# A change to a kernel

A Trainium2 kernel in Tile for eight cores. Each change is traced through the code before it is run; then its result is given, and at the end why.

## The inputs

From the reference program:

~~~python
kernel_name = 'mk_macaron_d1_jaxref_r8_359144'
~~~

The reference program's inputs, by name, type and shape, before any split over the cores:

~~~text
L0_attn_x: bfloat16 [2, 1024, 128]
L0_attn_Wq: bfloat16 [16, 128, 64]
L0_attn_Wk: bfloat16 [16, 128, 64]
L0_attn_Wv: bfloat16 [16, 128, 64]
L0_attn_Wo: bfloat16 [1024, 128]
L0_attn_gamma: bfloat16 [128]
L0_attn_beta: bfloat16 [128]
L0_ffn_shared_w1: bfloat16 [512, 128]
L0_ffn_shared_b1: bfloat16 [512]
L0_ffn_shared_w2: bfloat16 [128, 512]
L0_ffn_shared_b2: bfloat16 [128]
L0_ffn_router_w: bfloat16 [8, 128]
L0_ffn_router_b: bfloat16 [8]
L0_ffn_spec_w1: bfloat16 [8, 512, 128]
L0_ffn_spec_b1: bfloat16 [8, 512]
L0_ffn_spec_w2: bfloat16 [8, 128, 512]
L0_ffn_spec_b2: bfloat16 [8, 128]
~~~

## The kernel

This version passes the check below.

~~~python
from contextlib import ExitStack
from concourse import mybir, bass
F32 = mybir.dt.float32
BF = mybir.dt.bfloat16
U32 = mybir.dt.uint32
AF = mybir.ActivationFunctionType
OP = mybir.AluOpType
ENG = mybir.EngineType
GROUPS = [list(range(8))]
ALL = ("core_a", "core_b", "hbm")
def input_shard_spec():
    return {
        "L0_attn_x": (None, ALL, None),
        "L0_attn_Wq": (ALL, None, None),
        "L0_attn_Wk": (ALL, None, None),
        "L0_attn_Wv": (ALL, None, None),
        "L0_attn_Wo": (ALL, None),
    }
def kernel(tc, ins, outs):
    nc = tc.nc
    PS = bass.MemoryType.PSUM
    with (
        tc.tile_pool(name="const", bufs=1) as cp,
        tc.tile_pool(name="hbuf", bufs=4) as hp,
        tc.tile_pool(name="pbuf", bufs=4) as pp,
        tc.tile_pool(name="ps", bufs=2, space=PS) as ps_s,
        tc.tile_pool(name="pw", bufs=2, space=PS) as ps_w,
        tc.tile_pool(name="po", bufs=2, space=PS) as ps_o,
        tc.manual_schedule(engines={ENG.PE, ENG.Activation, ENG.DVE, ENG.Pool, ENG.SP}),
    ):
        Kernel(nc, tc, ins, outs, cp, hp, pp, ps_s, ps_w, ps_o).run()
class Kernel:
    def __init__(self, nc, tc, ins, outs, cp, hp, pp, ps_s, ps_w, ps_o):
        self.nc, self.tc, self.ins, self.out = nc, tc, ins, outs[0]
        self.cp, self.hp, self.pp, self.ps_s, self.ps_w, self.ps_o = cp, hp, pp, ps_s, ps_w, ps_o
        self.uid = 0
    def T(self, shape, dt, name):
        self.uid += 1
        return self.cp.tile(shape, dt, name=f"{name}_{self.uid}")
    def loads(self):
        nc, ins, T = self.nc, self.ins, self.T
        self.x0 = T([128, 2, 128], BF, "x0")
        nc.scalar.dma_start(out=self.x0[:], in_=ins["L0_attn_x"].rearrange("b p d -> p b d"))
        w1_s, w2_s = ins["L0_ffn_shared_w1"], ins["L0_ffn_shared_w2"]
        w1_e, w2_e = ins["L0_ffn_spec_w1"], ins["L0_ffn_spec_w2"]
        self.w1raw, self.w2 = [None] * 9, [None] * 9
        def tr1(lo, hi):
            t = T([128, (hi - lo) * 512], BF, "w1T")
            src = w1_s[:, :] if lo == 0 else w1_e[lo - 1 : hi - 1].rearrange("e f d -> (e f) d")
            nc.sync.dma_start_transpose(out=t[:], in_=src)
            for e in range(lo, hi):
                self.w1raw[e] = t[:, (e - lo) * 512 : (e - lo + 1) * 512]
        def tr2(lo, hi):
            t = T([128, 4, (hi - lo) * 128], BF, "w2T")
            src = w2_s[:, :] if lo == 0 else w2_e[lo - 1 : hi - 1].rearrange("e d f -> (e d) f")
            nc.sync.dma_start_transpose(out=t[:], in_=src)
            for e in range(lo, hi):
                self.w2[e] = t[:, :, (e - lo) * 128 : (e - lo + 1) * 128]
        self.w1p = T([128, 9, 512], BF, "w1p")
        self.rw = T([8, 128], BF, "rw")
        self.rb = T([8, 1], BF, "rb")
        self.zero = T([128, 512], BF, "zero")
        nc.vector.memset(self.zero[:], 0.0)
        self.b2 = T([128, 128], BF, "b2")
        nc.vector.memset(self.b2[:], 0.0)
        tr1(0, 1)
        nc.scalar.dma_start(out=self.rw[:], in_=ins["L0_ffn_router_w"][:, :])
        nc.scalar.dma_start(out=self.rb[:], in_=ins["L0_ffn_router_b"].rearrange("(e o) -> e o", o=1))
        tr2(0, 1)
        nc.gpsimd.dma_start(out=self.w1p[127:128, 0, :], in_=ins["L0_ffn_shared_b1"].rearrange("(o f) -> o f", o=1))
        nc.gpsimd.dma_start(out=self.w1p[127:128, 1:9, :], in_=ins["L0_ffn_spec_b1"].rearrange("(o e) f -> o e f", o=1))
        nc.gpsimd.dma_start(out=self.b2[0:8, :], in_=ins["L0_ffn_spec_b2"][:, :])
        nc.gpsimd.dma_start(out=self.b2[8:9, :], in_=ins["L0_ffn_shared_b2"].rearrange("(o d) -> o d", o=1))
        for lo, hi in ((1, 3), (3, 6), (6, 9)):
            tr1(lo, hi)
            tr2(lo, hi)
        self.wq, self.wk, self.wv = (T([128, 2, 64], BF, n) for n in ("wq", "wk", "wv"))
        self.wo = T([128, 128], BF, "wo")
        nc.sync.dma_start(out=self.wq[:], in_=ins["L0_attn_Wq"].rearrange("h d e -> d h e"))
        nc.sync.dma_start(out=self.wk[:], in_=ins["L0_attn_Wk"].rearrange("h d e -> d h e"))
        nc.sync.dma_start(out=self.wv[:], in_=ins["L0_attn_Wv"].rearrange("h d e -> d h e"))
        nc.sync.dma_start(out=self.wo[:], in_=ins["L0_attn_Wo"][:, :])
        self.gam, self.bet = T([128, 128], BF, "gam"), T([128, 128], BF, "bet")
        nc.sync.dma_start(out=self.gam[:], in_=ins["L0_attn_gamma"].rearrange("(o d) -> o d", o=1).to_broadcast([128, 128]))
        nc.sync.dma_start(out=self.bet[:], in_=ins["L0_attn_beta"].rearrange("(o d) -> o d", o=1).to_broadcast([128, 128]))
    def consts(self):
        nc, T = self.nc, self.T
        self.ident = T([128, 128], BF, "ident")
        nc.vector.memset(self.ident[:], 0.0)
        self.amat = T([128, 128], BF, "amat")
        nc.vector.memset(self.amat[:], 0.0)
        self.mhalf = T([128, 2], F32, "mhalf")
        nc.vector.memset(self.mhalf[:], -0.5)
        self.vaug = [T([128, 8, 2, 65], BF, f"vaug{b}") for b in range(2)]
        self.xnb = [T([128, 128], BF, f"xnb{b}") for b in range(2)]
        self.combp = [T([128, 128], BF, f"combp{b}") for b in range(2)]
        for b in range(2):
            nc.vector.memset(self.xnb[b][:, 127:128], 1.0)
            nc.vector.memset(self.combp[b][:], 0.0)
            nc.vector.memset(self.combp[b][:, 8:9], 1.0)
        i = self.ident[:]
        a = self.amat[:]
        nc.gpsimd.affine_select(out=a, in_=a, pattern=[[0, 128]], compare_op=OP.not_equal, fill=-1.0, base=-127, channel_multiplier=1)
        nc.gpsimd.affine_select(out=a, in_=a, pattern=[[-1, 128]], compare_op=OP.not_equal, fill=1.0, base=0, channel_multiplier=1)
        nc.gpsimd.affine_select(out=i, in_=i, pattern=[[-1, 128]], compare_op=OP.not_equal, fill=1.0, base=0, channel_multiplier=1)
        self.iota8 = T([128, 2, 2, 8], F32, "iota8")
        nc.gpsimd.iota(self.iota8[:], pattern=[[0, 4], [1, 8]], base=0, channel_multiplier=0, allow_small_or_imprecise_dtypes=True)
        for b in range(2):
            nc.gpsimd.memset(self.vaug[b][:, :, :, 64:65], 1.0)
        warm = T([128, 1], F32, "warm")
        nc.scalar.activation(warm[:], self.mhalf[:, 0:1], AF.Gelu_apprx_tanh)
    def router(self):
        nc, T = self.nc, self.T
        rwf, r127 = T([8, 128], F32, "rwf"), T([8, 1], F32, "r127")
        nc.vector.tensor_copy(r127[:], self.rw[:, 127:128])
        nc.vector.tensor_scalar(rwf[:], self.rw[:], r127[:], None, op0=OP.subtract)
        nc.vector.tensor_copy(rwf[:, 127:128], self.rb[:])
        rhl = T([8, 2, 128], BF, "rhl")
        nc.vector.tensor_copy(rhl[:, 0, :], rwf[:])
        nc.vector.tensor_tensor(rhl[:, 1, :], rwf[:], rhl[:, 0, :], op=OP.subtract)
        self.rhl = rhl
    def router_T(self):
        nc, T, rhl = self.nc, self.T, self.rhl
        prt = self.ps_w.tile([128, 2, 8], BF, name="prt", tag="w")
        for k in range(2):
            nc.tensor.transpose(prt[:, k, :], rhl[:, k, :], self.ident[0:8, 0:8])
        self.rT = T([128, 2, 8], BF, "rT")
        nc.vector.tensor_copy(self.rT[:], prt[:])
        nc.vector.tensor_scalar_mul(self.b2[0:8, :], self.b2[0:8, :], 2.0)
    def rstd(self, srcs, eps):
        nc, T = self.nc, self.T
        n = len(srcs)
        mv = T([128, n, 2], F32, "mv")
        for i, s in enumerate(srcs):
            st = T([128, 6], F32, "st")
            nc.vector.bn_stats(st[:], s)
            nc.vector.bn_aggr(mv[:, i, :], st[:])
        rs = T([128, n], F32, "rs")
        ve = T([128, n], F32, "ve")
        nc.vector.tensor_scalar_add(ve[:], mv[:, :, 1], eps)
        nc.gpsimd.tensor_tensor(rs[:], ve[:], self.mhalf[:, 0:n], op=OP.pow)
        return [(mv[:, i, 0:1], rs[:, i : i + 1]) for i in range(n)]
    def normal(self, out, src, m):
        self.nc.vector.tensor_scalar(out, src, m[0], m[1], op0=OP.subtract, op1=OP.mult)
    def transposed(self, src, out):
        pt = self.ps_w.tile([128, 128], BF, name="pt", tag="w")
        self.nc.tensor.transpose(pt[:], src, self.ident[:])
        self.nc.vector.tensor_copy(out, pt[:])
    def logits(self, xnT, n):
        nc, T = self.nc, self.T
        pl = self.ps_w.tile([128, n, 8], F32, name="pl", tag="w")
        m8, ix = T([128, n, 8], F32, "m8"), T([128, n, 8], U32, "ix")
        for i in range(n):
            for k in range(2):
                nc.tensor.matmul(pl[:, i, :], lhsT=xnT[:, i * 128 : (i + 1) * 128], rhs=self.rT[:, k, :], start=(k == 0), stop=(k == 1))
        lg = T([128, n, 8], F32, "lg")
        nc.vector.tensor_copy(lg[:], pl[:])
        for i in range(n):
            nc.vector.max(m8[:, i, :], lg[:, i, :])
            nc.vector.max_index(ix[:, i, :], m8[:, i, :], lg[:, i, :])
        ixf, df = T([128, n, 2], F32, "ixf"), T([128, n], F32, "df")
        nc.vector.tensor_tensor(df[:], m8[:, :, 0], m8[:, :, 1], op=OP.subtract)
        nc.vector.tensor_copy(ixf[:], ix[:, :, 0:2])
        eq = T([128, n, 2, 8], F32, "eq")
        wide = ixf[:].rearrange("p n (k o) -> p n k o", o=1).to_broadcast([128, n, 2, 8])
        nc.vector.tensor_tensor(eq[:], self.iota8[:, 0:n], wide, op=OP.is_equal)
        return df, eq
    def gate_weights(self, df, eq, n, halves, by_exp):
        nc, T = self.nc, self.T
        th, gw = T([128, n], F32, "th"), T([128, n, 2], F32, "gw")
        if by_exp:
            e1 = T([128, n], F32, "e1")
            nc.scalar.activation(th[:], df[:], AF.Exp, scale=-1.0)
            nc.vector.tensor_scalar(e1[:], th[:], 2.0, 2.0, op0=OP.mult, op1=OP.add)
            nc.vector.reciprocal(gw[:, :, 0], e1[:])
            nc.vector.tensor_tensor(gw[:, :, 1], gw[:, :, 0], th[:], op=OP.mult)
        else:
            nc.scalar.activation(th[:], df[:], AF.Tanh, scale=0.5)
            nc.vector.tensor_scalar(gw[:, :, 0], th[:], 0.25, 0.25, op0=OP.mult, op1=OP.add)
            nc.vector.tensor_scalar(gw[:, :, 1], th[:], -0.25, 0.25, op0=OP.mult, op1=OP.add)
        comb = T([128, n, 8], F32, "comb")
        cTs = {}
        wide = gw[:].rearrange("p n (k o) -> p n k o", o=1).to_broadcast([128, n, 2, 8])
        nc.vector.tensor_tensor(eq[:], eq[:], wide, op=OP.mult)
        nc.vector.tensor_tensor(comb[:], eq[:, :, 0, :], eq[:, :, 1, :], op=OP.add)
        for i, b in enumerate(halves):
            nc.gpsimd.tensor_copy(self.combp[b][:, 0:8], comb[:, i, :])
        return {b: comb[:, i, :] for i, b in enumerate(halves)}
    def gate_transposes(self, halves):
        nc = self.nc
        out = {}
        for b in halves:
            cT = self.T([128, 128], BF, "cT")
            self.transposed(self.combp[b][:], cT[:])
            out[b] = cT
        return out
    def warm(self, n):
        if n:
            pz = self.ps_s.tile([128, 512], F32, name="pz", tag="s")
            for _ in range(n):
                self.nc.tensor.matmul(pz[:], lhsT=self.zero[:, 0:128], rhs=self.zero[:], start=True, stop=True)
    def prep(self, e, on_act):
        nc = self.nc
        pw = self.ps_w.tile([128, 512], F32, name="pw", tag="w")
        nc.tensor.matmul(pw[:], lhsT=self.amat[:], rhs=self.w1raw[e], start=True, stop=True)
        if on_act:
            nc.scalar.copy(self.w1p[0:127, e, :], pw[0:127, :])
        else:
            nc.vector.tensor_copy(self.w1p[0:127, e, :], pw[0:127, :])
    def up(self, es, xnT, n):
        ph = self.ps_s.tile([128, 4 * len(es), n], F32, name="ph", tag="s")
        for k, e in enumerate(es):
            for c in range(4):
                self.nc.tensor.matmul(ph[:, 4 * k + c, :], lhsT=self.w1p[:, e, c * 128 : (c + 1) * 128], rhs=xnT, start=True, stop=True)
        return ph
    def gelu(self, ph, es, n):
        hb = self.hp.tile([128, 4 * len(es), n], BF, name="hb", tag="h")
        self.nc.scalar.activation(hb[:], ph[:], AF.Gelu_apprx_tanh)
        return hb
    def down(self, hb, es, halves, cT, comb, src, acc):
        nc = self.nc
        py = self.ps_o.tile([128, len(es), len(halves), 128], F32, name="py", tag="o")
        for k, e in enumerate(es):
            for i, b in enumerate(halves):
                for c in range(4):
                    nc.tensor.matmul(py[:, k, i, :], lhsT=hb[:, 4 * k + c, i * 128 : (i + 1) * 128], rhs=self.w2[e][:, c, :], start=(c == 0), stop=(c == 3 and e > 0))
                if e == 0:
                    nc.tensor.matmul(py[:, k, i, :], lhsT=cT[b][:], rhs=self.b2[:], start=False, stop=True)
        for k, e in enumerate(es):
            for i, b in enumerate(halves):
                if e == 0:
                    nc.vector.scalar_tensor_tensor(acc[b], py[:, k, i, :], 0.5, src[b], op0=OP.mult, op1=OP.add)
                else:
                    nc.vector.scalar_tensor_tensor(acc[b], py[:, k, i, :], comb[b][:, e - 1 : e], acc[b], op0=OP.mult, op1=OP.add)
    def ffn1(self, open_collective):
        T = self.T
        both = [0, 1]
        src = {b: self.x0[:, b, :] for b in both}
        xnT = T([128, 256], BF, "xnT1")
        self.warm(8)
        self.prep(0, True)
        self.warm(4)
        ms = self.rstd([src[0], src[1]], 1e-5)
        self.prep(1, True)
        self.router()
        for b in both:
            self.normal(self.xnb[b][:, 0:127], src[b][:, 0:127], ms[b])
        self.prep(2, True)
        self.router_T()
        for b in both:
            self.transposed(self.xnb[b][:], xnT[:, b * 128 : (b + 1) * 128])
        h = {}
        up = lambda e: self.up([e], xnT[:], 256)
        p0, p1 = up(0), up(1)
        df, eq = self.logits(xnT[:], 2)
        h[0] = self.gelu(p0, [0], 256)
        comb = self.gate_weights(df, eq, 2, both, False)
        self.cc = open_collective()
        h[1] = self.gelu(p1, [1], 256)
        acc = T([128, 2, 128], F32, "x1")
        self.x1 = {b: acc[:, b, :] for b in both}
        dn = lambda es, hv, hb: self.down(hb, es, hv, cT, comb, src, self.x1)
        self.prep(3, False)
        p2 = up(2)
        h[2] = self.gelu(p2, [2], 256)
        self.prep(4, False)
        cT = self.gate_transposes(both)
        dn([0], both, h[0])
        p = up(3)
        self.prep(5, False)
        dn([1], both, h[1])
        h[3] = self.gelu(p, [3], 256)
        p = up(4)
        dn([2], both, h[2])
        h[4] = self.gelu(p, [4], 256)
        self.prep(6, True)
        p = up(5)
        self.prep(7, False)
        dn([3], both, h[3])
        h[5] = self.gelu(p, [5], 256)
        pa = self.up([6, 7], xnT[:, 0:128], 128)
        self.prep(8, False)
        dn([4], both, h[4])
        ha = self.gelu(pa, [6, 7], 128)
        pb = self.up([8], xnT[:, 0:128], 128)
        hb = self.gelu(pb, [8], 128)
        dn([5], both, h[5])
        pc = self.up([6, 7], xnT[:, 128:256], 128)
        dn([6, 7], [0], ha)
        hc = self.gelu(pc, [6, 7], 128)
        pd = self.up([8], xnT[:, 128:256], 128)
        dn([8], [0], hb)
        hd = self.gelu(pd, [8], 128)
        self.ln2(0)
        dn([6, 7], [1], hc)
        self.ln2_send(0)
        dn([8], [1], hd)
        self.ln2(1)
        self.ln2_send(1)
        for b in both:
            self.x1b[b] = T([128, 128], F32, "x1b")
            self.nc.gpsimd.tensor_tensor(self.x1b[b][:], self.x1[b], self.bet[:], op=OP.add)
    def ln2(self, b):
        (m,) = self.rstd([self.x1[b]], 1e-5)
        self.xn2[b] = self.T([128, 128], BF, "xn2")
        self.normal(self.xn2[b][:], self.x1[b], m)
    def ln2_send(self, b):
        s = self.T([128, 128], BF, "xsend")
        self.transposed(self.xn2[b][:], s[:])
        n = self.cc.remote_dma_broadcast_einops(self.xa[b][:], s[:], remote_sem=self.cc.sems[b], repeat="R p f -> S p R f")
        self.cc.wait_inc(self.cc.sems[b], n, acquire=[self.xa[b][:]])
    def qkv(self, b, half, what, on_act=False):
        nc = self.nc
        xT = self.xa[b][:].rearrange("p r t -> p (r t)")
        sl = slice(half * 512, (half + 1) * 512)
        copy = nc.scalar.copy if on_act else nc.vector.tensor_copy
        if what in "qk":
            w, dst = (self.wq, self.qT[b]) if what == "q" else (self.wk, self.kT[b])
            pq = self.ps_w.tile([128, 512], F32, name="pq", tag="w")
            nc.tensor.matmul(pq[:], lhsT=w[:].rearrange("p h e -> p (h e)"), rhs=xT[:, sl], start=True, stop=True)
            copy(dst[:, sl], pq[:])
        else:
            pv = self.ps_w.tile([128, 4, 128], F32, name="pv", tag="w")
            for i in range(4):
                t0 = half * 4 + i
                nc.tensor.matmul(pv[:, i, :], lhsT=xT[:, t0 * 128 : (t0 + 1) * 128], rhs=self.wv[:].rearrange("p h e -> p (h e)"), start=True, stop=True)
            copy(self.vaug[b][:, half * 4 : half * 4 + 4, :, 0:64], pv[:].rearrange("p i (h e) -> p i h e", h=2))
    def scores(self, b, u):
        j, t0, t1 = u
        nc = self.nc
        js = slice(j * 128, (j + 1) * 128)
        s = self.ps_s.tile([128, 2, 512], F32, name="s", tag="s")
        for i in range(t0, t1):
            for h in range(2):
                hs = slice(h * 64, (h + 1) * 64)
                k = i - t0
                nc.tensor.matmul(s[:, h, k * 128 : (k + 1) * 128], lhsT=self.kT[b][hs, i * 128 : (i + 1) * 128], rhs=self.qT[b][hs, js], start=True, stop=True)
        return s
    def probs(self, u, s):
        j, t0, t1 = u
        nc, n = self.nc, t1 - t0
        p = self.pp.tile([128, 2, n * 128], BF, name="p", tag="P")
        nc.scalar.activation(p[:], s[:, :, 0 : n * 128], AF.Exp, scale=0.125)
        if t1 == j + 1:
            d = p[:, :, (n - 1) * 128 : n * 128]
            nc.gpsimd.affine_select(out=d, in_=d, pattern=[[0, 2], [1, 128]], compare_op=OP.is_ge, fill=0.0, base=0, channel_multiplier=-1)
        return p
    def av(self, b, u, p):
        j, t0, t1 = u
        nc = self.nc
        if j % 2 == 0 and t0 == 0:
            self.o = self.ps_o.tile([128, 2, 2, 65], F32, name="o", tag="o")
        for h in range(2):
            for i in range(t0, t1):
                k = i - t0
                nc.tensor.matmul(self.o[:, j % 2, h, :], lhsT=p[:, h, k * 128 : (k + 1) * 128], rhs=self.vaug[b][:, i, h, :], start=(j % 2 == 0 and h == 0 and i == 0), stop=(j % 2 == 1 and h == 1 and i == j))
    def norm(self, b, m):
        nc, o = self.nc, self.o
        rz = self.T([128, 2, 2], F32, "rz")
        nc.vector.reciprocal(rz[:], o[:, :, :, 64])
        ob = self.T([128, 2, 2, 64], BF, "ob")
        nc.vector.tensor_tensor(ob[:], o[:, :, :, 0:64], rz[:].rearrange("p a (h o) -> p a h o", o=1).to_broadcast([128, 2, 2, 64]), op=OP.mult)
        return ob
    def turn(self, ob):
        nc = self.nc
        pt = self.ps_w.tile([128, 2, 128], BF, name="pto", tag="w")
        for k in range(2):
            nc.tensor.transpose(pt[:, k, :], ob[:, k].rearrange("p h e -> p (h e)"), self.ident[:])
        oT = self.T([128, 2, 128], BF, "oT")
        nc.vector.tensor_copy(oT[:], pt[:])
        return oT
    def project(self, b, m, oT):
        nc = self.nc
        py = self.ps_w.tile([128, 2, 128], F32, name="pyo", tag="w")
        for k in range(2):
            nc.tensor.matmul(py[:, k, :], lhsT=oT[:, k, :], rhs=self.wo[:], start=True, stop=True)
        nc.vector.tensor_copy(self.ysend[b][:, 2 * m : 2 * m + 2, :], py[:])
    def send_y(self, b):
        n = self.cc.remote_dma_broadcast_einops(self.yr[b][:], self.ysend[b][:], remote_sem=self.cc.sems[2 + b], rearrange="R P S F -> S P R F")
        self.cc.wait_inc(self.cc.sems[2 + b], n, acquire=[self.yr[b][:]])
    def attention(self, b, fillers):
        units = []
        for j in range(8):
            units += [(j, 0, j + 1)] if j < 4 else [(j, 0, 4), (j, 4, j + 1)]
        n = len(units)
        S = {0: self.scores(b, units[0])}
        P = {}
        later = []
        for i in range(n + 1):
            if i < n:
                P[i] = self.probs(units[i], S[i])
            if i + 1 < n:
                S[i + 1] = self.scores(b, units[i + 1])
            for due in [x for x in later if x[0] <= i]:
                due[1]()
                later.remove(due)
            for f in fillers.get(i, []):
                f()
            if i >= 1:
                u = units[i - 1]
                self.av(b, u, P[i - 1])
                if u[0] % 2 == 1 and u[2] == u[0] + 1:
                    self.after_pair(b, u[0] // 2, i, later)
        return later
    def after_pair(self, b, m, i, later):
        ob = self.norm(b, m)
        cell = {}
        def one():
            cell["oT"] = self.turn(ob)
        def two():
            self.project(b, m, cell["oT"])
        later += [(i + 1, one), (i + 2, two)]
    def ysum(self, b):
        nc = self.nc
        py = self.ps_w.tile([128, 128], F32, name="pys", tag="w")
        for r in range(8):
            nc.tensor.matmul(py[:], lhsT=self.ident[:], rhs=self.yr[b][:, r, :], start=(r == 0), stop=(r == 7))
        y = self.T([128, 128], F32, "y")
        nc.vector.tensor_tensor(y[:], py[:], self.xn2[b][:], op=OP.add)
        return y
    def ln3(self, b, y):
        nc, T = self.nc, self.T
        (m,) = self.rstd([y[:]], 1e-3)
        yn = T([128, 128], F32, "yn")
        nc.vector.scalar_tensor_tensor(yn[:], y[:], m[0], self.gam[:], op0=OP.subtract, op1=OP.mult)
        self.x2[b] = T([128, 128], F32, "x2")
        nc.vector.scalar_tensor_tensor(self.x2[b][:], yn[:], m[1], self.x1b[b][:], op0=OP.mult, op1=OP.add)
    def ln4(self, b):
        (m,) = self.rstd([self.x2[b][:]], 1e-5)
        self.normal(self.xnb[b][:, 0:127], self.x2[b][:, 0:127], m)
    def ln4_T(self, b):
        self.xnT2[b] = self.T([128, 128], BF, "xnT2")
        self.transposed(self.xnb[b][:], self.xnT2[b][:])
    def finish(self, b):
        nc = self.nc
        osend = self.T([128, 128], BF, "osend")
        nc.vector.tensor_copy(osend[:], self.x3[b])
        n = self.cc.remote_dma_broadcast_einops(self.orec[b][:], osend[:], remote_sem=self.cc.sems[4 + b], repeat="R p f -> S p R f")
        self.cc.wait_inc(self.cc.sems[4 + b], n, acquire=[self.orec[b][:]])
        nc.sync.dma_start(out=self.out[b].rearrange("(r p) d -> p r d", p=128), in_=self.orec[b][:])
    EXPERTS = ([0, 1], [2, 3], [4, 5], [6, 7], [8])
    def run(self):
        T, tc = self.T, self.tc
        two = lambda shape, dt, name: [T(shape, dt, name + str(b)) for b in range(2)]
        self.xn2, self.x1b, self.x2, self.xnT2, self.x3 = ({} for _ in range(5))
        self.xa, self.yr, self.orec, self.ysend = (two([128, 8, 128], BF, n) for n in ("xa", "yr", "orec", "ysend"))
        self.qT, self.kT = two([128, 1024], BF, "qT"), two([128, 1024], BF, "kT")
        self.loads()
        self.consts()
        shared = [t[:] for t in self.xa + self.yr + self.orec]
        with ExitStack() as stack:
            self.ffn1(lambda: stack.enter_context(tc.collective(replica_groups=GROUPS, shared_outs=shared, sems=6)))
            for w, act in (("q", True), ("k", False), ("v", False)):
                self.qkv(0, 0, w, act)
            Q = lambda b, half, w: (lambda: self.qkv(b, half, w))
            later = self.attention(0, {0: [Q(0, 1, "q")], 1: [Q(0, 1, "k")], 2: [Q(0, 1, "v")], 6: [Q(1, 0, "q")], 8: [Q(1, 0, "k")], 10: [Q(1, 0, "v")]})
            st = {}
            def y0():
                st["y"] = self.ysum(0)
            def l3():
                self.ln3(0, st["y"])
            def lg():
                st["de"] = self.logits(self.xnT2[0][:], 1)
            def gw():
                st["comb"] = self.gate_weights(*st["de"], 1, [0], True)
            def gT():
                st["cT"] = self.gate_transposes([0])
            ends = [f for _, f in later]
            later = self.attention(
                1,
                {
                    0: [ends[0], Q(1, 1, "q")],
                    1: [ends[1], lambda: self.send_y(0), Q(1, 1, "k")],
                    2: [Q(1, 1, "v")],
                    5: [y0, l3],
                    6: [lambda: self.ln4(0)],
                    7: [lambda: self.ln4_T(0)],
                    8: [lg],
                    9: [gw],
                    11: [gT],
                },
            )
            comb, cT = st["comb"], st["cT"]
            es = self.EXPERTS
            xs = {0: self.x2[0][:]}
            self.x3[0] = T([128, 128], F32, "x3")[:]
            up = lambda b, k: self.up(es[k], self.xnT2[b][:], 128)
            ph = {0: up(0, 0)}
            later[0][1]()
            ph[1] = up(0, 1)
            later[1][1]()
            self.send_y(1)
            hb = {}
            for k in range(5):
                hb[k] = self.gelu(ph[k], es[k], 128)
                if k >= 1:
                    if k + 1 < 5:
                        ph[k + 1] = up(0, k + 1)
                    self.down(hb[k - 1], es[k - 1], [0], cT, comb, xs, self.x3)
            y1 = self.ysum(1)
            self.down(hb[4], es[4], [0], cT, comb, xs, self.x3)
            self.warm(8)
            self.ln3(1, y1)
            self.ln4(1)
            self.finish(0)
            self.ln4_T(1)
            xs[1] = self.x2[1][:]
            self.x3[1] = T([128, 128], F32, "x3")[:]
            ph = {0: up(1, 0)}
            df, eq = self.logits(self.xnT2[1][:], 1)
            ph[1] = up(1, 1)
            hb = {0: self.gelu(ph[0], es[0], 128)}
            comb = self.gate_weights(df, eq, 1, [1], False)
            cT = self.gate_transposes([1])
            for k in range(1, 5):
                hb[k] = self.gelu(ph[k], es[k], 128)
                if k + 1 < 5:
                    ph[k + 1] = up(1, k + 1)
                self.down(hb[k - 1], es[k - 1], [1], cT, comb, xs, self.x3)
            self.down(hb[4], es[4], [1], cT, comb, xs, self.x3)
            self.finish(1)
~~~

## The check

Each version is built for the chip and then run in the instruction-level simulator with its race detector on. The run must end, and the outputs must be finite and agree with the reference within bounds. A version can fail by a data race, a semaphore race, a deadlock, NaN or inf, wrong values, a read of memory that it has not written, or a refusal by the build. The simulator fills memory that was never written with NaN and refuses most reads of bytes that still belong to an earlier tile. Tile gives a tile its slot at its first write; tiles of one tag take their slots in the order in which the code first writes them, while other ready work may be reordered; a deadlock over slots is found when the kernel is built. The race detector takes semaphore waits and drains, with what follows from them, as order. Queue order serves between TensorE's matmuls and transposes, except in the row-tile case below; on another engine it does not order a compute instruction's write after an earlier compute instruction's read, whatever the distance. It also counts as data races, when nothing orders them, two engines on one PSUM bank and 32-partition quadrant, reads included; two matmuls from different row tiles of one tiling mode into one bank and quadrant; and two Pool instructions in which different Q7 cores both read or both write the same 16 partitions, the cores being counted from each operand's start partition. A wait on an engine's compute instruction covers its earlier compute instructions. Most reads of SBUF or PSUM bytes last written under another tensor's name are refused, padding included.

## Change 1, to the kernel above

~~~diff
--- before.py
+++ after.py
@@ -21,7 +21,7 @@
     PS = bass.MemoryType.PSUM
     with (
         tc.tile_pool(name="const", bufs=1) as cp,
-        tc.tile_pool(name="hbuf", bufs=4) as hp,
+        tc.tile_pool(name="hbuf", bufs=7) as hp,
         tc.tile_pool(name="pbuf", bufs=4) as pp,
         tc.tile_pool(name="ps", bufs=2, space=PS) as ps_s,
         tc.tile_pool(name="pw", bufs=2, space=PS) as ps_w,
@@ -66,14 +66,15 @@
         tr1(0, 1)
         nc.scalar.dma_start(out=self.rw[:], in_=ins["L0_ffn_router_w"][:, :])
         nc.scalar.dma_start(out=self.rb[:], in_=ins["L0_ffn_router_b"].rearrange("(e o) -> e o", o=1))
-        tr2(0, 1)
         nc.gpsimd.dma_start(out=self.w1p[127:128, 0, :], in_=ins["L0_ffn_shared_b1"].rearrange("(o f) -> o f", o=1))
         nc.gpsimd.dma_start(out=self.w1p[127:128, 1:9, :], in_=ins["L0_ffn_spec_b1"].rearrange("(o e) f -> o e f", o=1))
         nc.gpsimd.dma_start(out=self.b2[0:8, :], in_=ins["L0_ffn_spec_b2"][:, :])
         nc.gpsimd.dma_start(out=self.b2[8:9, :], in_=ins["L0_ffn_shared_b2"].rearrange("(o d) -> o d", o=1))
-        for lo, hi in ((1, 3), (3, 6), (6, 9)):
-            tr1(lo, hi)
-            tr2(lo, hi)
+        tr1(1, 5)
+        tr1(5, 9)
+        tr2(0, 1)
+        tr2(1, 5)
+        tr2(5, 9)
         self.wq, self.wk, self.wv = (T([128, 2, 64], BF, n) for n in ("wq", "wk", "wv"))
         self.wo = T([128, 128], BF, "wo")
         nc.sync.dma_start(out=self.wq[:], in_=ins["L0_attn_Wq"].rearrange("h d e -> d h e"))
@@ -233,73 +234,78 @@
                 else:
                     nc.vector.scalar_tensor_tensor(acc[b], py[:, k, i, :], comb[b][:, e - 1 : e], acc[b], op0=OP.mult, op1=OP.add)
     def ffn1(self, open_collective):
-        T = self.T
-        both = [0, 1]
-        src = {b: self.x0[:, b, :] for b in both}
-        xnT = T([128, 256], BF, "xnT1")
+        T, es = self.T, self.EXPERTS
+        src = {b: self.x0[:, b, :] for b in range(2)}
+        xnT = [T([128, 128], BF, "xnT1") for _ in range(2)]
+        up = lambda b, k: self.up(es[k], xnT[b][:], 128)
         self.warm(8)
         self.prep(0, True)
-        self.warm(4)
-        ms = self.rstd([src[0], src[1]], 1e-5)
-        self.prep(1, True)
-        self.router()
-        for b in both:
-            self.normal(self.xnb[b][:, 0:127], src[b][:, 0:127], ms[b])
-        self.prep(2, True)
+        self.warm(2)
+        for b in range(2):
+            (m,) = self.rstd([src[b]], 1e-5)
+            if b == 0:
+                self.router()
+            self.normal(self.xnb[b][:, 0:127], src[b][:, 0:127], m)
+            if b == 0:
+                self.transposed(self.xnb[b][:], xnT[b][:])
+                self.prep(1, True)
+        ph = {0: up(0, 0)}
+        self.prep(2, False)
+        self.prep(3, True)
+        h = {(0, 0): self.gelu(ph[0], es[0], 128)}
+        self.transposed(self.xnb[1][:], xnT[1][:])
+        ph[1] = up(0, 1)
         self.router_T()
-        for b in both:
-            self.transposed(self.xnb[b][:], xnT[:, b * 128 : (b + 1) * 128])
-        h = {}
-        up = lambda e: self.up([e], xnT[:], 256)
-        p0, p1 = up(0), up(1)
-        df, eq = self.logits(xnT[:], 2)
-        h[0] = self.gelu(p0, [0], 256)
-        comb = self.gate_weights(df, eq, 2, both, False)
+        self.prep(4, False)
+        self.prep(5, True)
+        h[0, 1] = self.gelu(ph[1], es[1], 128)
+        de = self.logits(xnT[0][:], 1)
+        ph[2] = up(0, 2)
+        self.prep(6, False)
+        self.prep(7, True)
+        h[0, 2] = self.gelu(ph[2], es[2], 128)
+        comb = self.gate_weights(*de, 1, [0], False)
+        ph[3] = up(0, 3)
+        self.prep(8, False)
+        h[0, 3] = self.gelu(ph[3], es[3], 128)
+        cT = self.gate_transposes([0])
+        de = self.logits(xnT[1][:], 1)
+        ph[4] = up(0, 4)
+        h[0, 4] = self.gelu(ph[4], es[4], 128)
+        comb.update(self.gate_weights(*de, 1, [1], False))
         self.cc = open_collective()
-        h[1] = self.gelu(p1, [1], 256)
         acc = T([128, 2, 128], F32, "x1")
-        self.x1 = {b: acc[:, b, :] for b in both}
-        dn = lambda es, hv, hb: self.down(hb, es, hv, cT, comb, src, self.x1)
-        self.prep(3, False)
-        p2 = up(2)
-        h[2] = self.gelu(p2, [2], 256)
-        self.prep(4, False)
-        cT = self.gate_transposes(both)
-        dn([0], both, h[0])
-        p = up(3)
-        self.prep(5, False)
-        dn([1], both, h[1])
-        h[3] = self.gelu(p, [3], 256)
-        p = up(4)
-        dn([2], both, h[2])
-        h[4] = self.gelu(p, [4], 256)
-        self.prep(6, True)
-        p = up(5)
-        self.prep(7, False)
-        dn([3], both, h[3])
-        h[5] = self.gelu(p, [5], 256)
-        pa = self.up([6, 7], xnT[:, 0:128], 128)
-        self.prep(8, False)
-        dn([4], both, h[4])
-        ha = self.gelu(pa, [6, 7], 128)
-        pb = self.up([8], xnT[:, 0:128], 128)
-        hb = self.gelu(pb, [8], 128)
-        dn([5], both, h[5])
-        pc = self.up([6, 7], xnT[:, 128:256], 128)
-        dn([6, 7], [0], ha)
-        hc = self.gelu(pc, [6, 7], 128)
-        pd = self.up([8], xnT[:, 128:256], 128)
-        dn([8], [0], hb)
-        hd = self.gelu(pd, [8], 128)
+        self.x1 = {b: acc[:, b, :] for b in range(2)}
+        dn = lambda b, k: self.down(h[b, k], es[k], [b], cT, comb, src, self.x1)
+        for k in range(5):
+            p = up(1, k)
+            if k == 1:
+                cT.update(self.gate_transposes([1]))
+            dn(0, k)
+            h[1, k] = self.gelu(p, es[k], 128)
         self.ln2(0)
-        dn([6, 7], [1], hc)
+        self.fold()
+        dn(1, 0)
+        dn(1, 1)
         self.ln2_send(0)
-        dn([8], [1], hd)
+        for k in (2, 3, 4):
+            dn(1, k)
         self.ln2(1)
-        self.ln2_send(1)
-        for b in both:
-            self.x1b[b] = T([128, 128], F32, "x1b")
-            self.nc.gpsimd.tensor_tensor(self.x1b[b][:], self.x1[b], self.bet[:], op=OP.add)
+    def fold(self):
+        nc = self.nc
+        qT, kT = self.T([128, 2, 128], BF, "wqT"), self.T([128, 128], BF, "wkT")
+        nc.gpsimd.memset(qT[:], 0.0)
+        pt = self.ps_w.tile([128, 128], BF, name="pt", tag="w")
+        nc.tensor.transpose(pt[:], self.wq[:].rearrange("p h e -> p (h e)"), self.ident[:])
+        for h in range(2):
+            hs = slice(h * 64, (h + 1) * 64)
+            nc.vector.tensor_copy(qT[hs, h, :], pt[hs, :])
+        self.transposed(self.wk[:].rearrange("p h e -> p (h e)"), kT[:])
+        pm = self.ps_w.tile([128, 2, 128], F32, name="pm", tag="w")
+        for h in range(2):
+            nc.tensor.matmul(pm[:, h, :], lhsT=qT[:, h, :], rhs=kT[:], start=True, stop=True)
+        self.wm = self.T([128, 2, 128], BF, "wm")
+        nc.vector.tensor_copy(self.wm[:], pm[:])
     def ln2(self, b):
         (m,) = self.rstd([self.x1[b]], 1e-5)
         self.xn2[b] = self.T([128, 128], BF, "xn2")
@@ -314,11 +320,10 @@
         xT = self.xa[b][:].rearrange("p r t -> p (r t)")
         sl = slice(half * 512, (half + 1) * 512)
         copy = nc.scalar.copy if on_act else nc.vector.tensor_copy
-        if what in "qk":
-            w, dst = (self.wq, self.qT[b]) if what == "q" else (self.wk, self.kT[b])
-            pq = self.ps_w.tile([128, 512], F32, name="pq", tag="w")
-            nc.tensor.matmul(pq[:], lhsT=w[:].rearrange("p h e -> p (h e)"), rhs=xT[:, sl], start=True, stop=True)
-            copy(dst[:, sl], pq[:])
+        if what != "v":
+            pq = self.ps_w.tile([128, 4, 128], F32, name="pq", tag="w")
+            nc.tensor.matmul(pq[:], lhsT=self.wm[:, what, :], rhs=xT[:, sl], start=True, stop=True)
+            copy(self.qm[b][:, half * 4 : half * 4 + 4, what, :], pq[:])
         else:
             pv = self.ps_w.tile([128, 4, 128], F32, name="pv", tag="w")
             for i in range(4):
@@ -328,21 +333,17 @@
     def scores(self, b, u):
         j, t0, t1 = u
         nc = self.nc
-        js = slice(j * 128, (j + 1) * 128)
-        s = self.ps_s.tile([128, 2, 512], F32, name="s", tag="s")
+        s = self.ps_s.tile([128, 4, 256], F32, name="s", tag="s")
         for i in range(t0, t1):
-            for h in range(2):
-                hs = slice(h * 64, (h + 1) * 64)
-                k = i - t0
-                nc.tensor.matmul(s[:, h, k * 128 : (k + 1) * 128], lhsT=self.kT[b][hs, i * 128 : (i + 1) * 128], rhs=self.qT[b][hs, js], start=True, stop=True)
+            nc.tensor.matmul(s[:, i - t0, :], lhsT=self.xa[b][:, i, :], rhs=self.qm[b][:, j].rearrange("p h s -> p (h s)"), start=True, stop=True)
         return s
     def probs(self, u, s):
         j, t0, t1 = u
         nc, n = self.nc, t1 - t0
-        p = self.pp.tile([128, 2, n * 128], BF, name="p", tag="P")
-        nc.scalar.activation(p[:], s[:, :, 0 : n * 128], AF.Exp, scale=0.125)
+        p = self.pp.tile([128, n, 2, 128], BF, name="p", tag="P")
+        nc.scalar.activation(p[:].rearrange("p n h s -> p n (h s)"), s[:, 0:n, :], AF.Exp, scale=0.125)
         if t1 == j + 1:
-            d = p[:, :, (n - 1) * 128 : n * 128]
+            d = p[:, n - 1]
             nc.gpsimd.affine_select(out=d, in_=d, pattern=[[0, 2], [1, 128]], compare_op=OP.is_ge, fill=0.0, base=0, channel_multiplier=-1)
         return p
     def av(self, b, u, p):
@@ -350,10 +351,9 @@
         nc = self.nc
         if j % 2 == 0 and t0 == 0:
             self.o = self.ps_o.tile([128, 2, 2, 65], F32, name="o", tag="o")
-        for h in range(2):
-            for i in range(t0, t1):
-                k = i - t0
-                nc.tensor.matmul(self.o[:, j % 2, h, :], lhsT=p[:, h, k * 128 : (k + 1) * 128], rhs=self.vaug[b][:, i, h, :], start=(j % 2 == 0 and h == 0 and i == 0), stop=(j % 2 == 1 and h == 1 and i == j))
+        for i in range(t0, t1):
+            for h in range(2):
+                nc.tensor.matmul(self.o[:, j % 2, h, :], lhsT=p[:, i - t0, h, :], rhs=self.vaug[b][:, i, h, :], start=(j % 2 == 0 and h == 0 and i == 0), stop=(j % 2 == 1 and h == 1 and i == j))
     def norm(self, b, m):
         nc, o = self.nc, self.o
         rz = self.T([128, 2, 2], F32, "rz")
@@ -378,15 +378,15 @@
     def send_y(self, b):
         n = self.cc.remote_dma_broadcast_einops(self.yr[b][:], self.ysend[b][:], remote_sem=self.cc.sems[2 + b], rearrange="R P S F -> S P R F")
         self.cc.wait_inc(self.cc.sems[2 + b], n, acquire=[self.yr[b][:]])
-    def attention(self, b, fillers):
+    def attention(self, b, order, fillers):
         units = []
-        for j in range(8):
+        for j in order:
             units += [(j, 0, j + 1)] if j < 4 else [(j, 0, 4), (j, 4, j + 1)]
         n = len(units)
         S = {0: self.scores(b, units[0])}
         P = {}
         later = []
-        for i in range(n + 1):
+        for i in range(n + 2):
             if i < n:
                 P[i] = self.probs(units[i], S[i])
             if i + 1 < n:
@@ -396,9 +396,9 @@
                 later.remove(due)
             for f in fillers.get(i, []):
                 f()
-            if i >= 1:
-                u = units[i - 1]
-                self.av(b, u, P[i - 1])
+            if i >= 2:
+                u = units[i - 2]
+                self.av(b, u, P[i - 2])
                 if u[0] % 2 == 1 and u[2] == u[0] + 1:
                     self.after_pair(b, u[0] // 2, i, later)
         return later
@@ -444,16 +444,21 @@
         two = lambda shape, dt, name: [T(shape, dt, name + str(b)) for b in range(2)]
         self.xn2, self.x1b, self.x2, self.xnT2, self.x3 = ({} for _ in range(5))
         self.xa, self.yr, self.orec, self.ysend = (two([128, 8, 128], BF, n) for n in ("xa", "yr", "orec", "ysend"))
-        self.qT, self.kT = two([128, 1024], BF, "qT"), two([128, 1024], BF, "kT")
+        self.qm = two([128, 8, 2, 128], BF, "qm")
         self.loads()
         self.consts()
         shared = [t[:] for t in self.xa + self.yr + self.orec]
         with ExitStack() as stack:
             self.ffn1(lambda: stack.enter_context(tc.collective(replica_groups=GROUPS, shared_outs=shared, sems=6)))
-            for w, act in (("q", True), ("k", False), ("v", False)):
+            for w, act in ((0, True), (1, False), ("v", False)):
                 self.qkv(0, 0, w, act)
             Q = lambda b, half, w: (lambda: self.qkv(b, half, w))
-            later = self.attention(0, {0: [Q(0, 1, "q")], 1: [Q(0, 1, "k")], 2: [Q(0, 1, "v")], 6: [Q(1, 0, "q")], 8: [Q(1, 0, "k")], 10: [Q(1, 0, "v")]})
+            def l2():
+                self.ln2_send(1)
+                for b in range(2):
+                    self.x1b[b] = T([128, 128], F32, "x1b")
+                    self.nc.gpsimd.tensor_tensor(self.x1b[b][:], self.x1[b], self.bet[:], op=OP.add)
+            later = self.attention(0, range(8), {0: [l2, Q(0, 1, 0)], 1: [Q(0, 1, 1)], 2: [Q(0, 1, "v")], 7: [Q(1, 0, 0)], 8: [Q(1, 0, 1)], 10: [Q(1, 0, "v")]})
             st = {}
             def y0():
                 st["y"] = self.ysum(0)
@@ -468,9 +473,10 @@
             ends = [f for _, f in later]
             later = self.attention(
                 1,
+                (2, 3, 4, 5, 6, 7, 0, 1),
                 {
-                    0: [ends[0], Q(1, 1, "q")],
-                    1: [ends[1], lambda: self.send_y(0), Q(1, 1, "k")],
+                    0: [ends[0], Q(1, 1, 0)],
+                    1: [ends[1], lambda: self.send_y(0), Q(1, 1, 1)],
                     2: [Q(1, 1, "v")],
                     5: [y0, l3],
                     6: [lambda: self.ln4(0)],
~~~

### Trace

1. The diff in order.
- Pool `hp`: 4 to 7 slots of tag "h" (at most 8*128*2 = 2048 B each).
- `loads`: weight transposes regrouped as (0,1), (1,5), (5,9), all w1 first.
- `ffn1`: rewritten per half and per expert pair; tags "s", "w", "o", "h"; `xnT` becomes two tiles.
- `fold`: new; builds `wqT`, `wkT`, `wm` through three "w" tiles.
- `qkv`: "q"/"k" replaced by head index 0/1, writing `self.qm[b][:, half*4 : half*4+4, what, :]`.
- `scores`/`probs`/`av`: score tile [128,4,256], P tile [128,n,2,128], K = 128 contraction on `xa`.
- `attention`: an `order` argument, lag between P and `av` raised from 1 to 2, loop `range(n + 2)`.
- `run`: `qm` replaces `qT`/`kT`; `l2` holds the second send and `x1b`; half 1 uses order (2,3,4,5,6,7,0,1); fillers renamed and one moved to 7.

2. Loads. `tr1(1, 5)` makes a [128, 2048] tile from 2048 rows by 128, and `w1raw[e]` slices it at (e-1)*512. `tr2(1, 5)` takes 512 rows by 512 into [128, 4, 512]. All nine entries of both lists are filled: 0, 1..4, 5..8. All plain transposes stay on `nc.sync`, one stream, so the corruption of two transposing streams in the Trainium skill's DMA page does not arise. Closed.

3. Are the preps ahead of their readers in `ffn1`? `up(0, 0)` needs experts 0 and 1: `prep(0, True)`, `prep(1, True)` precede. `up(0, 1)` needs 2, 3; `up(0, 2)` needs 4, 5; `up(0, 3)` needs 6, 7; `up(0, 4)` needs 8. Each pair is prepped above its line. Row 127 of `w1p` comes from the gpsimd loads. Closed by `self.prep(8, False)` ahead of `ph[4] = up(0, 4)`.

4. Slots in `ffn1`. Tag "s" has two slots: the two warm tiles, ph0, ph1, then ph2 on ph0's slot after `h = {(0, 0): self.gelu(ph[0], ...)}`; ph3 follows h[0,1], ph4 follows h[0,2], `up(1,0)` follows h[0,3]. Each release is earlier in program order. Tag "h": h[0,0..4] take five slots, h[1,0] and h[1,1] take the other two, and h[1,2] is the eighth and reuses h[0,0], read by `dn(0, 0)` two trips before. Last, h[1,4] reuses h[0,2], read at k = 2. No cycle.

5. Does `dn` see both gates? `dn(0, 0)` uses `cT[0]`, made by `gate_transposes([0])`. `comb.update` and `cT.update` (at k = 1) add half 1 before `dn(1, 0)`. In `down` for pair [0,1], expert 0's group ends with the `b2` matmul before expert 1's `start` clears the bank's bits, so only completed sums lose bits. Closed.

6. PSUM sum: "s" tiles of 8*128*4 = 4096 B are two banks, two slots make 4; "w" 2; "o" 2; total 8 of 8. It fits.

7. `fold`. `nc.gpsimd.memset(qT[:], 0.0)` clears both head planes, then VectorE copies partitions 0-63 and 64-127 into planes 0 and 1. The operands start at the same partition. `pm[:, h, :]` sums Wq[d,e]Wk[d',e] over head h's e, since the other rows are zero. With `lhsT=self.wm[:, what, :]`, `qm` holds the folded query at d', and `scores` multiplies it by `xa` at d'. The algebra matches q·k. GpSimd touches SBUF only. The output `pq[:]` is [128,4,128] against a moving [128,512]: equal element counts, one 2 KiB bank; the Trainium skill does not say whether a builder compares ranks, so no fault rests there.

8. `scores`/`av` layout. Each score matmul writes 256 fp32, half a bank, and none accumulates, so a later `start` clearing bits leaves the data. `probs` reads `s[:, 0:n, :]`, exactly n written blocks, and masks `p[:, n - 1]`, the diagonal block. In `av` the first matmul into `o` is j even, h = 0, i = 0 with start; the rest find bits clear and overwrite, then add. The new i-outer order leaves that first matmul first. Closed.

9. The lag of two. For n = 12, trips run i = 0..13. P[i] reuses P[i-4], whose `av` was at trip i-2, so four slots suffice. Unit 11 is consumed at i = 13 and leaves two entries in `later`, due at 14 and 15, matching `ends[0]`, `ends[1]` and `later[0][1]`, `later[1][1]`. For half 1 the pair 6,7 ends at unit 9, consumed at i = 11; its callbacks run at 12 and 13. Closed.

10. Who writes `qm[0]` before `scores(0, ...)`? `qkv(0, 0, 0)` and `qkv(0, 0, 1)` fill blocks 0..3 of both heads. The first unit with j = 4 is units[4], scored in trip i = 3. Fillers 0 and 1 have issued `Q(0, 1, 0)` and `Q(0, 1, 1)` by then. Half 0 is sound.

11. The same question for half 1 with the new order. Units are [0] (2,0,3), [1] (3,0,4), [2] (4,0,4), [3] (4,4,5), and so on. `Q(1, 0, 0)` at 7 and `Q(1, 0, 1)` at 8 of the first attention fill blocks 0..3, enough for units 0 and 1. Unit 2 has j = 4 and reads `self.qm[b][:, j].rearrange("p h s -> p (h s)")`, block 4 of both heads.

12. When is unit 2 scored? The trip body is `probs`, then `S[i + 1] = self.scores(b, units[i + 1])`, then due callbacks, then `for f in fillers.get(i, [])`. Trip 0 scores unit 1 and then runs `Q(1, 1, 0)`, writing head 0 of blocks 4..7. Trip 1 runs `probs(units[1])`, then scores units[2], and only afterwards reaches `1: [ends[1], lambda: self.send_y(0), Q(1, 1, 1)]`. So the matmul reads `qm[1][:, 4, 1, :]` one filler before its only writer.

13. Could other code have written those bytes? `qm` is made by `two([128, 8, 2, 128], BF, "qm")` with no memset; its only writer is the copy in `qkv`. `Q(1, 0, 1)` covers blocks 0..3 only. Could scheduling put the write first? A dependency runs from an earlier write to a later read in program order; here the read is traced first, so the later copy is held behind the read. The 128 columns of head 1 in block 4 are therefore unwritten on every schedule. The earlier order reached j = 4 only at units[4], in trip 3; the reordering removed that margin.

14. Remaining places. `v` of half 1 is filled at trip 2 and first needed by unit 3's `av` at trip 5. `l2` sends `xa[1]` in trip 0 of half 0, before `Q(1, 0, 0)` at trip 7; `x1b` is written there, ahead of `ln3`. `send_y(0)` follows `ends[1]`. Sound.

15. Ranking. One certain fault: in trip 1 of the second attention, PE reads never-written bytes of `qm[1]` block 4, head 1, before `Q(1, 1, 1)`. Those bytes hold the NaN fill, so NaN scores would be its consequence, but the read itself comes first. Nothing earlier was found to fail. The forecast is a failure by a read of memory that was never written.

Verdict before the run: it reads memory that it has not written, or goes out of bounds (chance of passing: 4 in 100).

### Result

The version read memory that it had not written, or went out of bounds.

~~~text
concourse.bass_interp.WorkerFailure: Worker process crashed during simulation: 1 (exit code 1), 2 (exit code 1), 3 (exit code 1), 4 (exit code 1), 5 (exit code 1), 6 (exit code 1), 8 (exit code 1)
Worker 1 raised RuntimeError: Attempt to read data for sbuf tensor qm1_10_123 (id: 15) accessed memory that's partially uninitialized
(The other workers' errors are in this exception's `raised`, and on stderr.)
~~~

## Trying a fix

Step 12 already found this fault. In the message, `qm1` is `self.qm[1]`, and "partially uninitialized" fits `scores` of units[2], (4, 0, 4), in trip 1: it reads both heads of block 4, of which head 1 awaits `Q(1, 1, 1)` in that trip's fillers.

~~~diff
--- before.py
+++ after.py
@@ -476,6 +476,6 @@
                 (2, 3, 4, 5, 6, 7, 0, 1),
                 {
-                    0: [ends[0], Q(1, 1, 0)],
-                    1: [ends[1], lambda: self.send_y(0), Q(1, 1, 1)],
+                    0: [ends[0], Q(1, 1, 0), Q(1, 1, 1)],
+                    1: [ends[1], lambda: self.send_y(0)],
                     2: [Q(1, 1, "v")],
                     5: [y0, l3],
~~~

Both heads of blocks 4 to 7 are now written in trip 0, ahead of the scoring of units[2] in trip 1. Tag "w" takes `pto` and two `pq` tiles in a row; the third waits only for the copy out of the first, so no cycle forms. The remaining risk is a race or wrong values in the second attention or in what follows it, which the crash hid; the recount of its units and slots found none. Chance of passing: 87 in 100.

The patched version passed the check.

The pass confirms that both heads of block 4 are written before units[2] is scored and that no second fault was hidden; the patched version was not run on a chip. It cures the fault and adds no order beyond that need. It gives up only the spread of the two fillers over trips 0 and 1. Running `for f in fillers.get(i, [])` ahead of `scores` in the trip body would be another place, untested.

## Why change 1 failed

A read depends only on writes traced before it; a write traced after it is held behind the read and cannot supply it. This follows from dependencies being taken in program order.

By the code, a chip would be harmed: the matmul would take stale SBUF bytes as head 1's queries for block 4. In the passing kernel, ascending order put j = 4 at units[4], scored in trip 3, after both fillers.

The trace in hindsight. Steps 11 to 13 decided it, and they hold.

Step 14 recounts correctly: unit 3, (4, 4, 5), is the first of half 1 to use `vaug` block 4, and its `av` is at i = 3 + 2 = 5, after the fill at trip 2.

Step 7 left open whether a builder compares the ranks of `pq[:]` and `xT[:, sl]`. The patched version, which keeps that matmul, passed, so the build accepts it.

To carry over. When a change reorders the units of a software-pipelined loop whose fillers produce its operands, recompute for each block the trip that first reads it, counting the one-trip-ahead `scores` that runs before that trip's fillers.
